# A change to a kernel

A Trainium2 kernel in Tile. Each change is traced through the code before it is run; then its result is given, and at the end why.

## The inputs

The reference program's inputs, by name, type and shape:

~~~text
x: float32 [64, 256, 256]
adj: float32 [64, 256, 256]
L0_gnn_w_se: float32 [3, 256]
L0_gnn_b_se: float32 [3]
L0_gnn_conv1_w: float32 [256, 256, 1]
L0_gnn_bn1_g: float32 [256]
L0_gnn_bn1_b: float32 [256]
L0_gnn_bn1_m: float32 [256]
L0_gnn_bn1_v: float32 [256]
L0_gnn_conv2_w: float32 [256, 256, 17]
L0_gnn_bn2_g: float32 [256]
L0_gnn_bn2_b: float32 [256]
L0_gnn_bn2_m: float32 [256]
L0_gnn_bn2_v: float32 [256]
L0_gnn_w_msg: float32 [256, 256]
L0_gnn_b_msg: float32 [256]
L0_gnn_w_ih: float32 [768, 512]
L0_gnn_b_ih: float32 [768]
L0_gnn_w_hh: float32 [768, 256]
L0_gnn_b_hh: float32 [768]
L1_gnn_W_rel: float32 [256, 256]
L1_gnn_b_rel: float32 [256]
L1_gnn_W_root: float32 [256, 256]
L1_gnn_ln_gamma: float32 [256]
L1_gnn_ln_beta: float32 [256]
~~~

## The kernel

This version passes the check below. Lines that stand in the diff are not repeated here, as marked.

~~~python
import math
from contextlib import ExitStack
import numpy as np
import concourse.bass as bass
import concourse.tile as tile
from concourse import mybir
from concourse.masks import make_identity
from concourse._compat import with_exitstack
F32 = mybir.dt.float32
AF = mybir.ActivationFunctionType
ALU = mybir.AluOpType
P = 128
B, N, D = 64, 256, 256
C = D // P
TAPS, PAD = 17, 8
EPS = 1e-5
R_MSG, R_REL, R_GAMMA, R_BETA, R_IH, R_HH = 0, 256, 512, 768, 1024, 1792
R_ALL = 2560
M, T = 16, 32
BG = 8
NB = B // BG
PI = math.pi
def leaf_angles(phi, m):
# ... lines 24 to 42 stand in the diff
    a = th - PI / 2 if q else th
    return math.tan(a), math.cos(a), q
@with_exitstack
def gnn_two_layers(
    ctx: ExitStack,
    tc: tile.TileContext,
    x: bass.AP,
    adjT: bass.AP,
    w1T: bass.AP,
    w2T: bass.AP,
    wseT: bass.AP,
    wmsgT: bass.AP,
    wihT: bass.AP,
    whhT: bass.AP,
    wrel: bass.AP,
    wroot: bass.AP,
    chan: bass.AP,
    rows: bass.AP,
    bse: bass.AP,
    out: bass.AP,
):
    nc = tc.nc
    const = ctx.enter_context(tc.tile_pool(name="const", bufs=1))
    work = ctx.enter_context(tc.tile_pool(name="work", bufs=2))
    psum = ctx.enter_context(tc.tile_pool(name="psum", bufs=8, space=bass.MemoryType.PSUM))
    def bank(name):
        return psum.tile([P, 512], F32, tag="ps", name=name)
    def stt(o, in0, s, in1, op0=ALU.mult, op1=ALU.add):
        nc.vector.scalar_tensor_tensor(o, in0, s, in1, op0=op0, op1=op1)
    ident = const.tile([P, P], F32)
    make_identity(nc, ident)
    mhalf = const.tile([P, 8], F32)
    nc.vector.memset(mhalf, -0.5)
    ones = const.tile([P, P], F32)
    nc.vector.memset(ones, 1.0)
    tm = tap_matrix()
    tb = np.zeros((2 * TAPS, 2 * NM), np.float32)
    tb[:TAPS, :NM] = tm
    tb[TAPS:, NM:] = tm
    tb_dram = nc.inline_tensor(tb, name="tap_matrix")
    ab = np.zeros((4, 2), np.float32)
    ab[:3, 0] = 1.0
    ab[3, 1] = 1.0
    ab_dram = nc.inline_tensor(ab, name="last_row_one")
    def x_by_tiles(b, q):
        t = work.tile([P, 4, D], F32, tag="xb", name="xb")
        nc.sync.dma_start(
            out=t, in_=x[b * BG:(b + 1) * BG].rearrange("g (t j) d -> (g t) j d", j=M)[:, 4 * q:4 * q + 4, :])
        return t
    def weight(src, k, n, name, eng, at=None):
        t = const.tile([P, k // P, n], F32, name=name) if at is None else at
        eng.dma_start(out=t, in_=src.rearrange("(c p) n -> p c n", p=P))
        return t
    w1 = weight(w1T, D, D, "w1", nc.scalar)
    chan_sb = const.tile([P, 8, C], F32)
    nc.scalar.dma_start(out=chan_sb, in_=chan)
    tap_sb = const.tile([2 * TAPS, 2 * NM], F32)
    nc.scalar.dma_start(out=tap_sb, in_=tb_dram.ap())
    lone = const.tile([4, 2], F32)
    nc.scalar.dma_start(out=lone, in_=ab_dram.ap())
    wms = const.tile([P, C, D + 4], F32)
    nc.vector.memset(wms[:, :, D + 3:], 0.0)
    nc.scalar.dma_start(out=wms[:, :, :D], in_=wmsgT.rearrange("(c p) n -> p c n", p=P))
    nc.scalar.dma_start(out=wms[:, :, D:D + 3], in_=wseT.rearrange("(c p) n -> p c n", p=P))
    bse_row = const.tile([P, 3], F32)
    nc.scalar.dma_start(out=bse_row, in_=bse.rearrange("r o -> o r").to_broadcast([P, 3]))
    bmsg = const.tile([P, D], F32)
    nc.scalar.dma_start(out=bmsg, in_=rows[:, R_MSG:R_MSG + D].to_broadcast([P, D]))
    brel = const.tile([P, D], F32)
    nc.scalar.dma_start(out=brel, in_=rows[:, R_REL:R_REL + D].to_broadcast([P, D]))
    brzn = const.tile([P, 4 * D], F32)
    nc.scalar.dma_start(out=brzn[:, :3 * D], in_=rows[:, R_IH:R_IH + 3 * D].to_broadcast([P, 3 * D]))
    nc.scalar.dma_start(out=brzn[:, 3 * D:], in_=rows[:, R_HH + 2 * D:R_HH + 3 * D].to_broadcast([P, D]))
    bhh = work.tile([P, 2 * D], F32, tag="rz", name="bhh")
    nc.scalar.dma_start(out=bhh, in_=rows[:, R_HH:R_HH + 2 * D].to_broadcast([P, 2 * D]))
    nc.vector.tensor_add(brzn[:, :2 * D], brzn[:, :2 * D], bhh)
    gb = const.tile([P, 2, C], F32)
    nc.scalar.dma_start(out=gb, in_=rows[:, R_GAMMA:R_GAMMA + 2 * D].rearrange("o (v c p) -> p (o v) c", p=P, c=C))
    bn_scale, bn_shift = [], []
    for i in range(2):
        g_, b_, m_, v_ = (chan_sb[:, 4 * i + j, :] for j in range(4))
        sc = const.tile([P, C], F32, name=f"bnsc{i}")
        sh = const.tile([P, C], F32, name=f"bnsh{i}")
        tmp = const.tile([P, C], F32, name=f"bntmp{i}")
        nc.gpsimd.tensor_scalar_add(tmp, v_, EPS)
        nc.gpsimd.tensor_tensor(sc, tmp, mhalf[:, :C], ALU.pow)
        nc.vector.tensor_mul(sc, sc, g_)
        nc.vector.tensor_mul(sh, m_, sc)
        nc.vector.tensor_sub(sh, b_, sh)
        bn_scale.append(sc)
        bn_shift.append(sh)
    bn2_row = const.tile([P, 2, D], F32)
    for i, v in enumerate((bn_scale[1], bn_shift[1])):
        ps = bank("ps_row")
        for c in range(C):
            dg = work.tile([P, P], F32, tag="dg", name="dg", bufs=1)
            nc.vector.tensor_scalar(dg, ident, v[:, c:c + 1], None, ALU.mult)
            nc.tensor.matmul(ps[:, c * P:(c + 1) * P], ones, dg, start=True, stop=True)
# ... lines 141 to 183 stand in the diff
            cs.append(c)
            br, bi = sl(re + k * size + h, h), sl(im + k * size + h, h)
# ... lines 186 to 195 stand in the diff
            while m < n and abs(cs[m] - cs[k]) < 1e-12:
                m += 1
            for base, t in ((re, t_re), (im, t_im)):
                a = halves(base + k * size, m - k, size, False)
# ... lines 200 to 237 stand in the diff
            levels.append([a for p_ in levels[-1] for a in (p_ / 2, p_ / 2 + PI)])
# ... lines 239 to 259 stand in the diff
            for c in range(C):
                ps = bank("ps_xTc")
# ... lines 262 to 267 stand in the diff
                ps = bank("ps_c1")
                for c in range(C):
# ... lines 270 to 366 stand in the diff
                    nc.tensor.transpose(ps[:, j * P:(j + 1) * P], X[:, V + 4 * q + j, o * P:(o + 1) * P], ident)
                pv = ps.rearrange("p (j g t) -> p j g t", j=4, g=BG)
                for h in range(2):
# ... lines 370 to 376 stand in the diff
    whh = weight(whhT, D, 3 * D, "whh", nc.scalar)
    wrr = const.tile([P, C, 2 * D], F32)
    nc.scalar.dma_start(out=wrr[:, :, :D], in_=wrel.rearrange("(c p) n -> p c n", p=P))
# ... lines 380 to 392 stand in the diff
            for n in range(C):
# ... lines 394 to 401 stand in the diff
                nc.tensor.matmul(ps[:, :D + 4], XT[k][:, c, m * P:(m + 1) * P], wms[:, c, :],
                                 start=(c == 0), stop=(c == C - 1))
            nc.vector.tensor_add(st[:, m, 0:3], ps[:, D:D + 3], bse_row)
# ... lines 405 to 430 stand in the diff
        ps = bank("ps_nmp")
        for d in range(C):
            for m in range(C):
# ... lines 434 to 460 stand in the diff
        stt(w, nn, 4.0, w)
        mv = work.tile([P, C, 2], F32, tag="mv", name="mv", bufs=4)
        for n in range(C):
            stats(mv, n, w[:, n, :])
        q = work.tile([P, 2, C], F32, tag="q", name="q", bufs=4)
        nc.gpsimd.tensor_scalar(q[:, 0, :], mv[:, :, 1], 4 * EPS, None, ALU.add)
        nc.gpsimd.tensor_scalar(q[:, 1, :], mv[:, :, 1], 1 + EPS, 4 * EPS * EPS, ALU.mult, ALU.add)
        nc.gpsimd.tensor_tensor(q, q, mhalf[:, :2 * C].rearrange("p (a c) -> p a c", a=2), ALU.pow)
# ... lines 469 to 486 stand in the diff
            for n in range(C):
                q = c * N + n * P
                nc.tensor.transpose(ps[:, q:q + P], H[k][:, n, c * P:(c + 1) * P], ident)
# ... lines 490 to 495 stand in the diff
            ps = bank("ps_out")
            for c in range(C):
# ... lines 498 to 505 stand in the diff
            for m in range(C):
# ... lines 507 to 512 stand in the diff
            stats(mv, n, y[:, n, :])
        q = work.tile([P, C], F32, tag="q3", name="q3", bufs=4)
        sh = work.tile([P, C], F32, tag="sh", name="sh3", bufs=4)
        nc.gpsimd.tensor_scalar(q, mv[:, :, 1], EPS / 4, None, ALU.add)
# ... lines 517 to 580 stand in the diff
           L1_gnn_W_rel, L1_gnn_b_rel, L1_gnn_W_root, L1_gnn_ln_gamma, L1_gnn_ln_beta):
    import concourse.bacc as bacc
    from concourse.bass_utils import run_bass_kernel_spmd
    a = np.asarray
    laid_out = {
        "x": a(x),
        "adjT": a(adj).transpose(0, 2, 1),
        "w1T": a(L0_gnn_conv1_w)[:, :, 0].T,
        "w2T": a(L0_gnn_conv2_w).transpose(1, 2, 0).reshape(C, P, TAPS, D),
        "wseT": a(L0_gnn_w_se).T,
        "wmsgT": a(L0_gnn_w_msg).T,
        "wihT": a(L0_gnn_w_ih).T,
        "whhT": a(L0_gnn_w_hh).T,
        "wrel": a(L1_gnn_W_rel),
        "wroot": a(L1_gnn_W_root),
        "chan": np.stack([a(v).reshape(C, P) for v in (
            L0_gnn_bn1_g, L0_gnn_bn1_b, L0_gnn_bn1_m, L0_gnn_bn1_v,
            L0_gnn_bn2_g, L0_gnn_bn2_b, L0_gnn_bn2_m, L0_gnn_bn2_v)]).transpose(2, 0, 1),
        "rows": np.concatenate([a(v) for v in (
            L0_gnn_b_msg, L1_gnn_b_rel, L1_gnn_ln_gamma, L1_gnn_ln_beta,
            L0_gnn_b_ih, L0_gnn_b_hh)]).reshape(1, R_ALL),
        "bse": a(L0_gnn_b_se).reshape(3, 1),
    }
    nc = bacc.Bacc("TRN2", target_bir_lowering=False, num_devices=1)
    arrays, args = {}, []
    for name, v in laid_out.items():
        v = np.ascontiguousarray(v)
        arrays[f"in_{name}_dram"] = v
        args.append(nc.dram_tensor(f"in_{name}_dram", v.shape, mybir.dt.from_np(v.dtype), kind="ExternalInput").ap())
    args.append(nc.dram_tensor("out_0_dram", (B, N, D), F32, kind="ExternalOutput").ap())
    with tile.TileContext(nc) as tc:
        gnn_two_layers(tc, *args)
    r = run_bass_kernel_spmd(nc, [arrays], core_ids=[0])
    return r.results[0]["out_0_dram"]
~~~

## The check

Each version is built for the chip and then run in the instruction-level simulator with its race detector on. The run must end, and the outputs must be finite and agree with the reference within bounds. A version can fail by a data race, a semaphore race, a deadlock, NaN or inf, wrong values, a read of memory that it has not written, or a refusal by the build. The simulator fills memory that was never written with NaN and refuses most reads of bytes that still belong to an earlier tile. Tile gives a tile its slot at its first write; tiles of one tag take their slots in the order in which the code first writes them, while other ready work may be reordered; a deadlock over slots is found when the kernel is built.

## Change 1, to the kernel above

~~~diff
--- before.py
+++ after.py
@@ -24,19 +24,22 @@
     if m == 1:
         return [phi]
     return leaf_angles(phi / 2, m // 2) + leaf_angles(phi / 2 + PI, m // 2)
-V, U, S, SLOTS = 0, 16, 32, 40
+V, U, S, S2, SLOTS = 0, 16, 32, 40, 48
+HP_LEN = 4 * C * BG * (M + 1)
+PE_WEIGHT = 0.15
+FRONT = 36.0
 LEAVES = [(V + k, V + 8 + k, a) for k, a in enumerate(leaf_angles(PI / 2, 8))]
 LEAVES += [(U + 8 + k, U + 12 + k, a) for k, a in enumerate(leaf_angles(PI / 2, 4))]
 LEAVES += [(U + 4 + k, U + 6 + k, a) for k, a in enumerate(leaf_angles(PI / 2, 2))]
 LEAVES += [(U + 2, U + 3, PI / 2)]
-NM = 3 * len(LEAVES) + 2
+NM = 3 * len(LEAVES) + 3
 def tap_matrix():
     k = np.arange(TAPS)
     cols = []
     for _, _, a in LEAVES:
         c, d = np.cos(k * a) / (T / 2), -np.sin(k * a) / (T / 2)
         cols += [c, d - c, c + d]
-    cols += [np.ones(TAPS) / T, (-1.0) ** k / T]
+    cols += [np.ones(TAPS) / T, (-1.0) ** k / T, np.zeros(TAPS)]
     return np.stack(cols, 1).astype(np.float32)
 def quarter(th):
     q = th >= PI / 2
@@ -141,43 +144,48 @@
         nc.scalar.copy(bn2_row[:, i, :], ps[:, :D])
     w2m = tc.dram_tile([NM, C, P, D], F32, name="w2m")
     def filters():
+        scale = bn2_row[:2 * NM, 0, :].unsqueeze(1).to_broadcast([2 * NM, 2, D])
         for c in range(C):
             for p0 in range(0, P // 2, 8):
                 wt = work.tile([2 * TAPS, 8, D], F32, tag="xc", name="wt", bufs=3)
                 for h in range(2):
                     q = p0 + h * P // 2
-                    nc.sync.dma_start(out=wt[h * TAPS:(h + 1) * TAPS],
-                                      in_=w2T[c, q:q + 8].rearrange("p k o -> k p o"))
+                    src = w2T[c, q:q + 8].rearrange("p k o -> k p o")
+                    nc.sync.dma_start(out=wt[h * TAPS:h * TAPS + 16], in_=src[:16])
+                    nc.sync.dma_start(out=wt[h * TAPS + 16:(h + 1) * TAPS], in_=src[16:])
                 for k in range(0, 8, 4):
                     wo = work.tile([2 * NM, 4, D], F32, tag="rz", name="wo")
                     for j in range(0, 4, 2):
                         ps = bank("ps_w")
                         nc.tensor.matmul(ps[:2 * NM], tap_sb, wt[:, k + j:k + j + 2, :].rearrange("k p o -> k (p o)"),
                                          start=True, stop=True)
-                        nc.vector.tensor_mul(
-                            wo[:, j:j + 2, :], ps[:2 * NM].rearrange("f (p o) -> f p o", p=2),
-                            bn2_row[:2 * NM, 0, :].unsqueeze(1).to_broadcast([2 * NM, 2, D]))
+                        pv, wv = ps[:2 * NM].rearrange("f (p o) -> f p o", p=2), wo[:, j:j + 2, :]
+                        if j == 0:
+                            nc.vector.tensor_mul(wv, pv, scale)
+                        else:
+                            nc.scalar.copy(wv, pv)
+                            nc.gpsimd.tensor_mul(wv, wv, scale)
                     for h in range(2):
                         q = p0 + h * P // 2 + k
-                        nc.scalar.dma_start(out=w2m[:, c, q:q + 4, :], in_=wo[h * NM:(h + 1) * NM])
-                yield
-    X = const.tile([P, SLOTS, D], F32)
-    HP = []
-    for h in range(2):
-        HP.append(const.tile([P, 4, C, BG, M + 1], F32, name=f"hp{h}"))
-        e = 0 if h == 0 else M
-        nc.gpsimd.memset(HP[h][:, :, :, :, e:e + 1], 0.0)
+                        nc.sync.dma_start(out=w2m[:, c, q:q + 4, :], in_=wo[h * NM:(h + 1) * NM])
+                    yield
+    XF = const.tile([P, S2 * D + 2 * HP_LEN], F32)
+    X = XF[:, :SLOTS * D].rearrange("p (s e) -> p s e", e=D)
+    HP = [XF[:, S2 * D + h * HP_LEN:S2 * D + (h + 1) * HP_LEN].rearrange("p (j c g k) -> p j c g k", j=4, c=C, g=BG)
+          for h in range(2)]
     XC = {}
     def sl(a, n, step=1):
         return X[:, a:a + n] if step == 1 else X[:, a:a + (n - 1) * step + 1:step]
+    def cost(n):
+        return 0.15 + 0.265 * n
     def halves(base, n, size, second):
         v = X[:, base:base + n * size].rearrange("p (n s) e -> p n s e", s=size)
         return v[:, :, size // 2:, :] if second else v[:, :, :size // 2, :]
     def temps(a, n, size):
         return X[:, a:a + n * size].rearrange("p (n s) e -> p n s e", s=size)
-    def split(re, im, size, phis):
+    def split(re, im, size, phis, tmp):
         h, n = size // 2, len(phis)
-        t_re, t_im = S, S + n * h
+        t_re, t_im = tmp, tmp + n * h
         cs = []
         for k, phi in enumerate(phis):
             tan, c, turned = quarter(phi / 2)
@@ -186,10 +194,13 @@
             tr, ti = sl(t_re + k * h, h), sl(t_im + k * h, h)
             if turned:
                 stt(tr, br, -tan, bi, op1=ALU.subtract)
+                yield cost(h)
                 stt(ti, bi, -tan, br)
             else:
                 stt(tr, bi, -tan, br)
+                yield cost(h)
                 stt(ti, br, tan, bi)
+            yield cost(h)
         k = 0
         while k < n:
             m = k
@@ -200,38 +211,45 @@
                 b = halves(base + k * size, m - k, size, True)
                 tt = temps(t + k * h, m - k, h)
                 stt(b, tt, -cs[k], a)
+                yield cost((m - k) * h)
                 stt(a, tt, cs[k], a)
+                yield cost((m - k) * h)
             k = m
-    def merge(re, im, size, phis, scales):
+    def merge(re, im, size, phis, scales, tmp, new):
         h, n = size // 2, len(phis)
-        t_re, t_im = S, S + n * h
+        t_re, t_im = tmp, tmp + n * h
         same = all(abs(x0 - x1) < 1e-12 for s0, s1 in scales for x0, x1 in zip(s0, s1))
         for base, t in ((re, t_re), (im, t_im)):
             a, b = halves(base, n, size, False), halves(base, n, size, True)
             tt = temps(t, n, h)
             if same:
                 nc.vector.tensor_sub(tt, a, b)
+                yield cost(n * h)
                 nc.vector.tensor_add(a, a, b)
+                yield cost(n * h)
                 continue
             assert n == 1 and h % 2 == 0
             for j in range(2):
                 rho = scales[0][1][j] / scales[0][0][j]
                 a2, b2 = sl(base + j, h // 2, 2), sl(base + h + j, h // 2, 2)
                 stt(sl(t + j, h // 2, 2), b2, -rho, a2)
+                yield cost(h // 2)
                 stt(a2, b2, rho, a2)
-        new = []
+                yield cost(h // 2)
         for k, phi in enumerate(phis):
             tan, c, turned = quarter(phi / 2)
             hr, hi = sl(re + k * size + h, h), sl(im + k * size + h, h)
             dr, di = sl(t_re + k * h, h), sl(t_im + k * h, h)
             if turned:
                 stt(hr, dr, -tan, di)
+                yield cost(h)
                 stt(hi, di, -tan, dr, op1=ALU.subtract)
             else:
                 stt(hr, di, tan, dr)
+                yield cost(h)
                 stt(hi, dr, -tan, di)
+            yield cost(h)
             new.append(scales[k][0] + [c * s for s in scales[k][0]])
-        return new
     def tree(phi, size):
         levels = [[phi]]
         while size > 2:
@@ -239,21 +257,90 @@
             size //= 2
         return levels
     TREES = [(V, V + 8, 8), (U + 8, U + 12, 4), (U + 4, U + 6, 2)]
-    def split_all(re, im, size):
+    def split_all(re, im, size, tmp):
         for phis in tree(PI / 2, size):
-            split(re, im, size, phis)
+            yield from split(re, im, size, phis, tmp)
             size //= 2
-            yield
-    def merge_all(re, im, size, result):
+    def merge_all(re, im, size, tmp, result):
         levels = tree(PI / 2, size)
         scales = [[1.0] for _ in range(size)]
         s = 2
         for phis in reversed(levels):
-            scales = merge(re, im, s, phis, [(scales[2 * k], scales[2 * k + 1]) for k in range(len(phis))])
+            new = []
+            yield from merge(re, im, s, phis, [(scales[2 * k], scales[2 * k + 1]) for k in range(len(phis))], tmp, new)
+            scales = new
             s *= 2
-            yield
         result.append(scales[0])
+    def butterflies(pairs):
+        for o, a, b, n, add in pairs:
+            (nc.vector.tensor_add if add else nc.vector.tensor_sub)(sl(o, n), sl(a, n), sl(b, n))
+            yield cost(n)
+    def split_u():
+        yield from butterflies([
+            (S2, U, U + 8, 8, True), (U + 8, U, U + 8, 8, False),
+            (U, S2, S2 + 4, 4, True), (U + 4, S2, S2 + 4, 4, False),
+            (S2, U, U + 2, 2, True), (U + 2, U, U + 2, 2, False),
+            (U, S2, S2 + 1, 1, True), (U + 1, S2, S2 + 1, 1, False)])
+        for re, im, size in TREES[:0:-1]:
+            yield from split_all(re, im, size, S2)
+        yield from butterflies([(S2, U + 8, U + 12, 4, True), (S2 + 4, U + 4, U + 6, 2, True),
+                                (S2 + 6, U + 2, U + 3, 1, True)])
+    def load_w(first, n):
+        t = work.tile([P, 3, C, D], F32, tag="w2", name="w2")
+        nc.sync.dma_start(out=t[:, :n], in_=w2m[first:first + n].rearrange("f c p o -> p f c o"))
+        return t
+    def product(ps, slot, w, m):
+        for c in range(C):
+            nc.tensor.matmul(ps, X[:, slot, c * P:(c + 1) * P], w[:, m, c, :], start=(c == 0), stop=(c == C - 1))
+    def products(first, sums):
+        p1, p2, p3 = bank("ps_k1"), bank("ps_k2"), bank("ps_k3")
+        re, im, _ = LEAVES[first]
+        for k in range(2):
+            w = load_w(3 * (first + k), 3)
+            at = slice(k * D, (k + 1) * D)
+            product(p1[:, at], sums + k, w, 0)
+            product(p2[:, at], re + k, w, 1)
+            product(p3[:, at], im + k, w, 2)
+        def take():
+            k1 = sl(sums, 2).rearrange("p s e -> p (s e)")
+            nc.scalar.copy(k1, p1)
+            nc.vector.tensor_sub(sl(re, 2).rearrange("p s e -> p (s e)"), k1, p3)
+            nc.vector.tensor_add(sl(im, 2).rearrange("p s e -> p (s e)"), k1, p2)
+        return take
+    def last_products():
+        w = load_w(3 * 14, 3)
+        wr = load_w(3 * 15, 2)
+        p1, p2, p3 = bank("ps_k1"), bank("ps_k2"), bank("ps_k3")
+        product(p1[:, :D], S2 + 6, w, 0)
+        product(p1[:, D:], U + 2, w, 1)
+        product(p2[:, :D], U + 3, w, 2)
+        product(p3[:, :D], U, wr, 0)
+        product(p3[:, D:], U + 1, wr, 1)
+        def take():
+            nc.scalar.copy(X[:, S2 + 6, :], p1[:, :D])
+            nc.scalar.copy(X[:, U + 1, :], p3[:, D:])
+            nc.vector.tensor_sub(X[:, U + 2, :], X[:, S2 + 6, :], p2[:, :D])
+            nc.vector.tensor_add(X[:, U + 3, :], X[:, S2 + 6, :], p1[:, D:])
+            nc.vector.tensor_add(X[:, U, :], p3[:, :D], bn2_row[:, 1, :])
+        return take
+    def beside(makes, vector, total):
+        spent = 0.0
+        for i, make in enumerate(makes):
+            take = make()
+            yield PE_WEIGHT * 5.2
+            while spent < total * (i + 1) / len(makes):
+                t = next(vector, None)
+                if t is None:
+                    break
+                spent += t
+                yield t
+            take()
+            yield 2 * cost(2)
+        yield from vector
     def conv(b):
+        for h in range(2):
+            e = 0 if h == 0 else M
+            nc.gpsimd.memset(HP[h][:, :, :, :, e:e + 1], 0.0)
         for q in (0, 2, 1, 3):
             xb = x_by_tiles(b, q)
             xTc = work.tile([P, C, 512], F32, tag="xTc", name="xTc", bufs=1)
@@ -262,6 +349,7 @@
                 for j in range(4):
                     nc.tensor.transpose(ps[:, j * P:(j + 1) * P], xb[:, j, c * P:(c + 1) * P], ident)
                 nc.scalar.copy(xTc[:, c, :], ps)
+            yield PE_WEIGHT
             hp = HP[0] if q >= 2 else HP[1]
             at = 1 if q >= 2 else 0
             for o in range(C):
@@ -270,97 +358,40 @@
                     nc.tensor.matmul(ps, w1[:, c, o * P:(o + 1) * P], xTc[:, c, :], start=(c == 0), stop=(c == C - 1))
                 nc.scalar.activation(hp[:, :, o, :, at:at + M], ps.rearrange("p (j g t) -> p j g t", j=4, g=BG),
                                      AF.Relu, bias=bn_shift[0][:, o:o + 1], scale=bn_scale[0][:, o:o + 1])
-            yield
-            r0 = (4 * q + PAD) % M
-            hv = hp.rearrange("p j c g k -> p (j c g) k")
-            for first, op in ((U + r0, ALU.add), (V + r0, ALU.subtract)):
-                nc.vector.tensor_tensor(sl(first, 4).rearrange("p s (r t) -> p (s r) t", t=M),
-                                        hv[:, :, 0:M], hv[:, :, 1:M + 1], op)
-            yield
-        nc.vector.tensor_add(sl(S, 8), sl(U, 8), sl(U + 8, 8))
-        nc.vector.tensor_sub(sl(U + 8, 8), sl(U, 8), sl(U + 8, 8))
-        nc.vector.tensor_add(sl(U, 4), sl(S, 4), sl(S + 4, 4))
-        nc.vector.tensor_sub(sl(U + 4, 4), sl(S, 4), sl(S + 4, 4))
-        yield
-        nc.vector.tensor_add(sl(S, 2), sl(U, 2), sl(U + 2, 2))
-        nc.vector.tensor_sub(sl(U + 2, 2), sl(U, 2), sl(U + 2, 2))
-        nc.vector.tensor_add(sl(U, 1), sl(S, 1), sl(S + 1, 1))
-        nc.vector.tensor_sub(sl(U + 1, 1), sl(S, 1), sl(S + 1, 1))
-        for re, im, size in TREES[::-1]:
-            yield from split_all(re, im, size)
-        nc.vector.tensor_add(sl(S, 8), sl(V, 8), sl(V + 8, 8))
-        yield
-        def load_w(first, n):
-            t = work.tile([P, 3, C, D], F32, tag="w2", name="w2")
-            nc.sync.dma_start(out=t[:, :n], in_=w2m[first:first + n].rearrange("f c p o -> p f c o"))
-            return t
-        def product(ps, slot, w, m):
-            for c in range(C):
-                nc.tensor.matmul(ps, X[:, slot, c * P:(c + 1) * P], w[:, m, c, :], start=(c == 0), stop=(c == C - 1))
-        def products(first, sums):
-            p1, p2, p3 = bank("ps_k1"), bank("ps_k2"), bank("ps_k3")
-            re, im, _ = LEAVES[first]
-            for k in range(2):
-                w = load_w(3 * (first + k), 3)
-                at = slice(k * D, (k + 1) * D)
-                product(p1[:, at], sums + k, w, 0)
-                product(p2[:, at], re + k, w, 1)
-                product(p3[:, at], im + k, w, 2)
-            k1 = sl(sums, 2)
-            nc.scalar.copy(k1.rearrange("p s e -> p (s e)"), p1)
-            nc.vector.tensor_sub(sl(re, 2).rearrange("p s e -> p (s e)"), k1.rearrange("p s e -> p (s e)"), p3)
-            nc.vector.tensor_add(sl(im, 2).rearrange("p s e -> p (s e)"), k1.rearrange("p s e -> p (s e)"), p2)
-        for k in range(0, 8, 2):
-            products(k, S + k)
-            yield
+                yield PE_WEIGHT * 1.7
+            def fold(r0, hp):
+                hv = hp.rearrange("p j c g k -> p (j c g) k")
+                for first, op in ((V + r0, ALU.subtract), (U + r0, ALU.add)):
+                    nc.vector.tensor_tensor(sl(first, 4).rearrange("p s (r t) -> p (s r) t", t=M),
+                                            hv[:, :, 0:M], hv[:, :, 1:M + 1], op)
+                    yield cost(4)
+            yield from fold((4 * q + PAD) % M, hp)
+        yield from split_all(*TREES[0], S)
+        yield from butterflies([(S, V, V + 8, 8, True)])
+        yield from beside([lambda k=k: products(k, S + k) for k in range(0, 8, 2)], split_u(), 22.0)
         scales = []
-        yield from merge_all(*TREES[0], scales)
-        nc.vector.tensor_add(sl(S, 4), sl(U + 8, 4), sl(U + 12, 4))
-        nc.vector.tensor_add(sl(S + 4, 2), sl(U + 4, 2), sl(U + 6, 2))
-        nc.vector.tensor_add(sl(S + 6, 1), sl(U + 2, 1), sl(U + 3, 1))
-        yield
-        for k in range(8, 14, 2):
-            products(k, S + k - 8)
-            yield
-        w = load_w(3 * 14, 3)
-        wr = load_w(3 * 15, 2)
-        p1, p2, p3 = bank("ps_k1"), bank("ps_k2"), bank("ps_k3")
-        product(p1[:, :D], S + 6, w, 0)
-        product(p1[:, D:], U + 2, w, 1)
-        product(p2[:, :D], U + 3, w, 2)
-        product(p3[:, :D], U, wr, 0)
-        product(p3[:, D:], U + 1, wr, 1)
-        nc.scalar.copy(X[:, S + 6, :], p1[:, :D])
-        nc.vector.tensor_sub(X[:, U + 2, :], X[:, S + 6, :], p2[:, :D])
-        nc.vector.tensor_add(X[:, U + 3, :], X[:, S + 6, :], p1[:, D:])
-        nc.vector.tensor_add(X[:, U, :], p3[:, :D], bn2_row[:, 1, :])
-        nc.scalar.copy(X[:, U + 1, :], p3[:, D:])
-        yield
-        yield from merge_all(*TREES[1], scales)
-        yield from merge_all(*TREES[2], scales)
+        yield from beside([lambda k=k: products(k, S2 + k - 8) for k in range(8, 14, 2)] + [last_products],
+                          merge_all(*TREES[0], S, scales), 28.0)
+        yield from merge_all(*TREES[1], S2, scales)
+        yield from merge_all(*TREES[2], S2, scales)
         sv, s8, s4 = scales
-        nc.vector.tensor_add(sl(S, 1), sl(U, 1), sl(U + 1, 1))
-        nc.vector.tensor_sub(sl(S + 1, 1), sl(U, 1), sl(U + 1, 1))
-        nc.vector.tensor_add(sl(U, 2), sl(S, 2), sl(U + 2, 2))
-        nc.vector.tensor_sub(sl(U + 2, 2), sl(S, 2), sl(U + 2, 2))
+        yield from butterflies([(S2, U, U + 1, 1, True), (S2 + 1, U, U + 1, 1, False),
+                                (U, S2, U + 2, 2, True), (U + 2, S2, U + 2, 2, False)])
         for j in range(2):
-            stt(sl(S + j, 2, 2), sl(U + 4 + j, 2, 2), s4[j], sl(U + j, 2, 2))
-            stt(sl(S + 4 + j, 2, 2), sl(U + 4 + j, 2, 2), -s4[j], sl(U + j, 2, 2))
-        yield
+            stt(sl(S2 + j, 2, 2), sl(U + 4 + j, 2, 2), s4[j], sl(U + j, 2, 2))
+            yield cost(2)
+            stt(sl(S2 + 4 + j, 2, 2), sl(U + 4 + j, 2, 2), -s4[j], sl(U + j, 2, 2))
+            yield cost(2)
         for j in range(4):
-            stt(sl(U + j, 2, 4), sl(U + 8 + j, 2, 4), s8[j], sl(S + j, 2, 4))
-            stt(sl(U + 8 + j, 2, 4), sl(U + 8 + j, 2, 4), -s8[j], sl(S + j, 2, 4))
-        yield
+            stt(sl(U + j, 2, 4), sl(U + 8 + j, 2, 4), s8[j], sl(S2 + j, 2, 4))
+            yield cost(2)
+            stt(sl(U + 8 + j, 2, 4), sl(U + 8 + j, 2, 4), -s8[j], sl(S2 + j, 2, 4))
+            yield cost(2)
         for j in range(8):
             stt(sl(V + j, 2, 8), sl(V + j, 2, 8), sv[j], sl(U + j, 2, 8))
-            if j % 4 == 3:
-                yield
-        for q in (0, 2, 1, 3):
-            xb = x_by_tiles(b, q)
-            nc.vector.tensor_add(sl(V + 4 * q, 4), sl(V + 4 * q, 4), xb)
-        yield
+            yield cost(2)
         xcs = [work.tile([P, C, 4, N], F32, tag="xc", name="xc", bufs=3) for _ in range(2)]
-        for q in range(4):
+        def channels(q):
             for o in range(C):
                 ps = bank("ps_xc")
                 for j in range(4):
@@ -370,7 +401,16 @@
                     nc.scalar.activation(
                         xcs[h][:, o].rearrange("p g (t j) -> p j g t", j=M)[:, 4 * q:4 * q + 4],
                         pv[:, :, 4 * h:4 * h + 4, :], AF.Relu)
-            yield
+                yield 1.0
+        before = None
+        for q in range(4):
+            xb = x_by_tiles(b, q)
+            nc.vector.tensor_add(sl(V + 4 * q, 4), sl(V + 4 * q, 4), xb)
+            yield cost(4)
+            if before:
+                yield from before
+            before = channels(q)
+        yield from before
         for g in range(BG):
             XC[b * BG + g] = (xcs[g // 4], g % 4)
     wih = weight(wihT, 2 * D, 3 * D, "wih", nc.scalar)
@@ -380,13 +420,15 @@
     nc.scalar.dma_start(out=wrr[:, :, D:], in_=wroot.rearrange("(c p) n -> p c n", p=P))
     nc.gpsimd.tensor_scalar(wrr, wrr, 0.5, None, ALU.mult)
     nc.gpsimd.tensor_scalar(brel, brel, 0.5, None, ALU.mult)
-    XG, ADJ, XT, NMP, AT, MSG, X1, H = {}, {}, {}, {}, {}, {}, {}, {}
+    XG, ADJ, XT, NMP, AT, MSG, X1, H, ST, RZ, OUTS = ({} for _ in range(11))
     def load(k):
+        if k >= B:
+            return
         XG[k] = work.tile([P, C, D], F32, tag="x", name="x", bufs=3)
         nc.sync.dma_start(out=XG[k], in_=x[k].rearrange("(c p) d -> p c d", p=P))
         ADJ[k] = work.tile([P, C, N], F32, tag="adj", name="adj", bufs=4)
         nc.sync.dma_start(out=ADJ[k], in_=adjT[k].rearrange("(c p) n -> p c n", p=P))
-    def messages(k):
+    def transposes(k):
         XT[k] = work.tile([P, C, N], F32, tag="xT", name="xT", bufs=3)
         ps = bank("ps_xT")
         for c in range(C):
@@ -394,8 +436,9 @@
                 q = c * N + n * P
                 nc.tensor.transpose(ps[:, q:q + P], XG[k][:, n, c * P:(c + 1) * P], ident)
         nc.scalar.copy(XT[k].rearrange("p c n -> p (c n)"), ps)
+    def messages(k):
         MSG[k] = work.tile([P, C, D], F32, tag="msg", name="msg")
-        st = work.tile([P, C, 4], F32, tag="st", name="st")
+        st = work.tile([P, C, 4], F32, tag="st", name="st", bufs=3)
         for m in range(C):
             ps = bank("ps_msg")
             for c in range(C):
@@ -405,26 +448,31 @@
             nc.vector.tensor_add(MSG[k][:, m, :], ps[:, :D], bmsg)
         nc.scalar.activation(MSG[k], MSG[k], AF.Relu)
         sq = work.tile([P, C, 3], F32, tag="sq", name="sq")
-        ns = work.tile([P, C], F32, tag="ns", name="ns")
+        ns = work.tile([P, C], F32, tag="ns", name="ns", bufs=3)
         nc.gpsimd.tensor_mul(sq, st[:, :, 0:3], st[:, :, 0:3])
         nc.gpsimd.tensor_add(ns, sq[:, :, 0], sq[:, :, 1])
         nc.gpsimd.tensor_add(ns, ns, sq[:, :, 2])
         nc.gpsimd.tensor_scalar(st[:, :, 3], ns, -0.5, None, ALU.mult)
         nc.gpsimd.tensor_scalar(ns, ns, -1.0, None, ALU.mult)
-        return st, ns
-    def distances(k, st, ns):
+        ST[k] = (st, ns)
+    def factors(k):
+        st, ns = ST[k]
         ps = bank("ps_sT")
         for m in range(C):
             nc.tensor.transpose(ps[:4, m * P:(m + 1) * P], st[:, m, :], ident)
         lr = work.tile([4, 2, N], F32, tag="lr", name="lr", bufs=1)
         nc.scalar.activation(lr[:, 0, :], ps[:4, :N], AF.Identity, bias=lone[:, 1:2], scale=lone[:, 0:1])
         nc.vector.tensor_copy(lr[:, 1, :], ps[:4, :N])
+        ST[k] = (lr, ns)
+    def distances(k):
+        lr, ns = ST[k]
         AT[k] = work.tile([P, C, N], F32, tag="AT", name="AT")
         ps = bank("ps_dist")
         for m in range(C):
             nc.tensor.matmul(ps[:, m * N:(m + 1) * N], lr[:, 0, m * P:(m + 1) * P], lr[:, 1, :], start=True, stop=True)
         for m in range(C):
             nc.scalar.activation(AT[k][:, m, :], ps[:, m * N:(m + 1) * N], AF.Exp, bias=ns[:, m:m + 1], scale=2.0)
+    def mask(k):
         nc.vector.tensor_mul(AT[k], AT[k], ADJ[k])
     def passing(k):
         NMP[k] = work.tile([P, C, N], F32, tag="nmp", name="nmp")
@@ -434,27 +482,42 @@
                 nc.tensor.matmul(ps[:, d * N:(d + 1) * N], MSG[k][:, m, d * P:(d + 1) * P], AT[k][:, m, :],
                                  start=(m == 0), stop=(m == C - 1))
         nc.scalar.copy(NMP[k].rearrange("p c n -> p (c n)"), ps)
-    def gates(k, n, rz, gn):
+    def inputs(k, n):
         xc, g = XC[k]
         q = slice(n * P, (n + 1) * P)
-        ins = [xc[:, 0, g, q], xc[:, 1, g, q], NMP[k][:, 0, q], NMP[k][:, 1, q]]
-        prz, pn = bank("ps_rz"), bank("ps_n")
+        return q, [NMP[k][:, 0, q], NMP[k][:, 1, q], xc[:, 0, g, q], xc[:, 1, g, q]], (2, 3, 0, 1)
+    def gates_rz(k, n):
+        if n == 0:
+            RZ[k] = (work.tile([P, C, 2 * D], F32, tag="rz", name="rz"),
+                     work.tile([P, C, 2 * D], F32, tag="gn", name="gn"))
+        q, ins, order = inputs(k, n)
+        prz = bank("ps_rz")
         for c in range(C):
             nc.tensor.matmul(prz, XT[k][:, c, q], whh[:, c, 0:2 * D], start=(c == 0), stop=False)
-        for i, t in enumerate(ins):
-            nc.tensor.matmul(prz, t, wih[:, i, 0:2 * D], start=False, stop=(i == 3))
+        for i, t in zip(order, ins):
+            nc.tensor.matmul(prz, t, wih[:, i, 0:2 * D], start=False, stop=(i == 1))
+        rz = RZ[k][0]
+        nc.vector.tensor_add(rz[:, n, :], prz, brzn[:, :2 * D])
+        nc.scalar.activation(rz[:, n, :], rz[:, n, :], AF.Tanh, scale=0.5)
+    def gates_n(k, n):
+        q, ins, order = inputs(k, n)
+        pn = bank("ps_n")
         for c in range(C):
             nc.tensor.matmul(pn[:, D:], XT[k][:, c, q], whh[:, c, 2 * D:], start=(c == 0), stop=(c == C - 1))
-        for i, t in enumerate(ins):
-            nc.tensor.matmul(pn[:, :D], t, wih[:, i, 2 * D:], start=(i == 0), stop=(i == 3))
-        nc.vector.tensor_add(rz[:, n, :], prz, brzn[:, :2 * D])
-        nc.scalar.activation(rz[:, n, :], rz[:, n, :], AF.Tanh, scale=0.5)
-        nc.vector.tensor_add(gn[:, n, :], pn, brzn[:, 2 * D:])
-    def update(k, rz, gn):
+        for j, (i, t) in enumerate(zip(order, ins)):
+            nc.tensor.matmul(pn[:, :D], t, wih[:, i, 2 * D:], start=(j == 0), stop=(j == 3))
+        nc.vector.tensor_add(RZ[k][1][:, n, :], pn, brzn[:, 2 * D:])
+    def stats(mv, k, src):
+        st = work.tile([P, 6], F32, tag="bst", name="bst", bufs=4)
+        nc.vector.bn_stats(st, src)
+        nc.vector.bn_aggr(mv[:, k, :], st)
+    def update(k):
+        rz, gn = RZ[k]
         nn = work.tile([P, C, D], F32, tag="nn", name="nn", bufs=1)
         stt(nn, rz[:, :, :D], 1.0, gn[:, :, D:], op0=ALU.add, op1=ALU.mult)
         stt(nn, nn, 0.5, gn[:, :, :D])
         nc.scalar.activation(nn, nn, AF.Tanh)
+        yield
         w = work.tile([P, C, D], F32, tag="w", name="w", bufs=1)
         nc.vector.tensor_sub(w, XG[k], nn)
         stt(w, rz[:, :, D:], 3.0, w, op0=ALU.add, op1=ALU.mult)
@@ -469,18 +532,16 @@
         sh = work.tile([P, C], F32, tag="sh", name="sh", bufs=4)
         nc.gpsimd.tensor_mul(sh, mv[:, :, 0], q[:, 0, :])
         nc.gpsimd.tensor_scalar(sh, sh, -1.0, None, ALU.mult)
-        H[k] = work.tile([P, C, D], F32, tag="h", name="h")
-        X1[k] = work.tile([P, C, D], F32, tag="x1", name="x1", bufs=3)
+        yield
+        H[k] = work.tile([P, C, D], F32, tag="h", name="h", bufs=1)
+        X1[k] = work.tile([P, C, D], F32, tag="x1", name="x1", bufs=2)
         for n in range(C):
             nc.vector.tensor_scalar(H[k][:, n, :], w[:, n, :], mv[:, n, 0:1], q[:, 1, n:n + 1],
                                     ALU.subtract, ALU.mult)
         for n in range(C):
             nc.scalar.activation(X1[k][:, n, :], w[:, n, :], AF.Identity, bias=sh[:, n:n + 1], scale=q[:, 0, n:n + 1])
-    def stats(mv, k, src):
-        st = work.tile([P, 6], F32, tag="bst", name="bst", bufs=4)
-        nc.vector.bn_stats(st, src)
-        nc.vector.bn_aggr(mv[:, k, :], st)
-    def project(k):
+        yield
+    def transposes_h(k):
         hT = work.tile([P, C, N], F32, tag="hT", name="hT", bufs=1)
         ps = bank("ps_hT")
         for c in range(C):
@@ -490,6 +551,9 @@
         for c in range(C):
             nc.scalar.activation(hT[:, c, :], ps[:, c * N:(c + 1) * N], AF.Identity,
                                  bias=gb[:, 1, c:c + 1], scale=gb[:, 0, c:c + 1])
+        H[k] = hT
+    def project(k):
+        hT = H[k]
         hr = work.tile([P, C, D], F32, tag="hr", name="hr", bufs=1)
         outs = []
         for n in range(C):
@@ -498,8 +562,9 @@
                 nc.tensor.matmul(ps, hT[:, c, n * P:(n + 1) * P], wrr[:, c, :], start=(c == 0), stop=(c == C - 1))
             nc.scalar.copy(hr[:, n, :], ps[:, :D])
             outs.append(ps)
-        return hr, outs
-    def aggregate(k, hr, outs):
+        OUTS[k] = (hr, outs)
+    def aggregate(k):
+        hr, outs = OUTS[k]
         y = work.tile([P, C, D], F32, tag="y", name="y")
         for n in range(C):
             po = outs[n][:, D:]
@@ -507,6 +572,7 @@
                 nc.tensor.matmul(po, ADJ[k][:, m, n * P:(n + 1) * P], hr[:, m, :], start=False, stop=(m == C - 1),
                                  skip_group_check=True)
             nc.vector.tensor_add(y[:, n, :], po, brel)
+        yield
         stt(y, y, 0.0, X1[k], op0=ALU.max, op1=ALU.add)
         mv = work.tile([P, C, 2], F32, tag="mv", name="mv3", bufs=4)
         for n in range(C):
@@ -517,64 +583,101 @@
         nc.gpsimd.tensor_tensor(q, q, mhalf[:, :C], ALU.pow)
         nc.gpsimd.tensor_mul(sh, mv[:, :, 0], q)
         nc.gpsimd.tensor_scalar(sh, sh, -1.0, None, ALU.mult)
+        yield
         for n in range(C):
             nc.scalar.activation(y[:, n, :], y[:, n, :], AF.Identity, bias=sh[:, n:n + 1], scale=q[:, n:n + 1])
         nc.scalar.dma_start(out=out[k].rearrange("(c p) d -> p c d", p=P), in_=y)
-    first = conv(0)
-    fl = filters()
-    for i in range(8):
-        next(first)
-        next(fl, None)
-        next(fl, None)
-    for _ in fl:
-        pass
-    load(0)
-    load(1)
-    pre = messages(0)
-    for _ in first:
-        pass
-    distances(0, *pre)
-    passing(0)
-    n_steps = 0
-    for b in range(NB):
-        coming = conv(b + 1) if b + 1 < NB else iter(())
-        done, steps, points = 0, 60, 4 * BG - 3
-        at = 0
-        def pump():
-            nonlocal done, at
-            at += 1
-            while done < steps * at / points:
-                if next(coming, "end") == "end":
-                    done = 10 ** 9
-                    break
-                done += 1
-        for i in range(BG):
-            k = b * BG + i
-            if k + 2 < B:
+        yield
+    def step(g):
+        if g is not None:
+            next(g, None)
+    with tc.manual_schedule(engines={mybir.EngineType.PE, mybir.EngineType.DVE, mybir.EngineType.Activation,
+                             mybir.EngineType.Pool, mybir.EngineType.SP}):
+        first, total = conv(0), 0.0
+        fl = filters()
+        for i in range(32):
+            next(fl)
+            while total < FRONT * (i + 1) / 32:
+                total += next(first)
+        for _ in fl:
+            pass
+        load(0)
+        load(1)
+        early = [lambda: transposes(0), lambda: messages(0), lambda: transposes(1), lambda: messages(1),
+                 lambda: factors(0), lambda: distances(0), lambda: mask(0), lambda: passing(0)]
+        mark = total
+        for t in first:
+            total += t
+            if early and total > mark + 6.0:
+                mark = total
+                early.pop(0)()
+        for f in early:
+            f()
+        POINTS = 10
+        y_left = None
+        for b in range(NB):
+            coming = conv(b + 1) if b + 1 < NB else iter(())
+            done, at, goal = 0.0, 0, BG * POINTS - 4
+            def pump():
+                nonlocal done, at
+                at += 1
+                while done < total * at / goal:
+                    t = next(coming, None)
+                    if t is None:
+                        done = 1e9
+                    else:
+                        done += t
+            for k in range(b * BG, (b + 1) * BG):
                 load(k + 2)
-            rz = work.tile([P, C, 2 * D], F32, tag="rz", name="rz")
-            gn = work.tile([P, C, 2 * D], F32, tag="gn", name="gn")
-            gates(k, 0, rz, gn)
-            pump()
-            if k + 1 < B:
-                pre = messages(k + 1)
-            gates(k, 1, rz, gn)
-            if k + 1 < B:
-                distances(k + 1, *pre)
-            pump()
-            if k > 0:
-                res = project(k - 1)
-            pump()
-            if k + 1 < B:
-                passing(k + 1)
-            update(k, rz, gn)
-            if k > 0:
-                aggregate(k - 1, *res)
-            pump()
-        for _ in coming:
-            pass
-    res = project(B - 1)
-    aggregate(B - 1, *res)
+                up = update(k)
+                agg = None
+                gates_rz(k, 0)
+                pump()
+                if k + 1 < B:
+                    factors(k + 1)
+                gates_n(k, 0)
+                pump()
+                step(y_left)
+                if k > 0:
+                    transposes_h(k - 1)
+                if k + 1 < B:
+                    distances(k + 1)
+                pump()
+                gates_rz(k, 1)
+                if k + 1 < B:
+                    mask(k + 1)
+                pump()
+                gates_n(k, 1)
+                pump()
+                if k > 0:
+                    project(k - 1)
+                step(up)
+                pump()
+                if k + 2 < B:
+                    transposes(k + 2)
+                step(up)
+                pump()
+                if k + 1 < B:
+                    passing(k + 1)
+                pump()
+                if k > 0:
+                    agg = aggregate(k - 1)
+                step(agg)
+                step(up)
+                pump()
+                if k + 2 < B:
+                    messages(k + 2)
+                step(agg)
+                pump()
+                y_left = agg
+            for _ in coming:
+                pass
+        step(y_left)
+        transposes_h(B - 1)
+        project(B - 1)
+        agg = aggregate(B - 1)
+        for _ in range(3):
+            step(agg)
 def kernel(x, adj, L0_gnn_w_se, L0_gnn_b_se, L0_gnn_conv1_w, L0_gnn_bn1_g, L0_gnn_bn1_b, L0_gnn_bn1_m,
            L0_gnn_bn1_v, L0_gnn_conv2_w, L0_gnn_bn2_g, L0_gnn_bn2_b, L0_gnn_bn2_m, L0_gnn_bn2_v,
            L0_gnn_w_msg, L0_gnn_b_msg, L0_gnn_w_ih, L0_gnn_b_ih, L0_gnn_w_hh, L0_gnn_b_hh,
~~~

### Trace

1. The diff, in order.
- Constants: `S2` is 40 and `SLOTS` is 48. `HP_LEN` is new, and `NM` gains one column.
- `filters`: each wt load is split into two DMAs. Half of the scaling moves to ScalarE plus GpSimd, the w2m stores move to SP, and there is a yield per k.
- `XF` replaces the X and HP tiles.
- `split` and `merge` become generators; they and the tree helpers `split_all` and `merge_all` gain a `tmp` base.
- `products`/`take`, `last_products` and `beside` interleave PE work with DVE work.
- `conv` refills the HP edges on each run, and `channels` lags by one q.
- The graph stages are cut finer. Tags change: st 3, ns 3, h 1, x1 2.
- The driver runs inside `tc.manual_schedule` on five engines.

2. Filter shapes. LEAVES holds 8+4+2+1 = 15, so NM = 3*15+3 = 48. `cols` gives 45+3 = 48 columns, which agrees. `tap_sb` is [34, 96] and `ps[:2 * NM]` has 96 partitions. wt rows are written 0–15, 16, 17–32 and 33, all 34 before the matmul. `load_w(3 * 15, 2)` reads filters 45 and 46; the zero filter 47 is written and never read. `nc.gpsimd.tensor_mul(wv, wv, scale)` has only SBUF operands (wo and bn2_row). That satisfies the Trainium skill's PSUM page, under which GpSimd cannot touch PSUM; the PSUM read is done by `nc.scalar.copy(wv, pv)`.

3. Does X overlap HP? X covers floats 0–12287. `HP[0]` starts at 40*256 = 10240, and HP_LEN is 4*2*8*17 = 1088, so HP covers 10240–12415. XF is 12416 floats, and `HP[1]` ends exactly there. Slots 40–47 (S2) therefore share bytes with HP. The question becomes one of lifetimes. HP is last read by `fold` of q=3. The first S2 write is in `split_u`, after the V split. S2 is last read in the `stt(... s8[j], sl(S2 + j, 2, 4))` group, before the next conv begins. S2 destroys the zero edges, but `conv` repeats the memset of column 0 in HP[0] and column M in HP[1] on every run. All of these accesses go through one tile, so Tile's access history orders the overlaps.

4. Are all slots filled? q = 0, 2, 1, 3 gives r0 = 8, 0, 12, 4, so V and U receive 16 slots each. Both `o` halves and all 16 inner columns of hp are written before each fold. The reversed order of the two folds is harmless: both read hp, and they write different slots.

5. Data through the transform. The V split uses S temporaries with n*h = 4, hence 8 slots, 32–39. S is then V + V+8. Beside it, `split_u` touches only U and S2. Its butterflies repeat the removed sequence with S2 for S, and `TREES[:0:-1]` gives trees 2 and 1. Its last group fills S2+0..3, S2+4..5 and S2+6. Products 8, 10 and 12 read S2+0, +2 and +4, and last_products reads S2+6. `beside` ends with `yield from vector`, so the sums exist before the second `beside`. That one runs the V merge in S and V only. The merges of trees 1 and 2 use S2 after every product has been taken. Scales are appended in the order sv, s8, s4, as unpacked.

6. Could `load_w` be traced before all w2m stores? `filters` yields 2*8*2 = 32 times, each after its stores. conv costs before the first product are as follows. Each q costs 0.15 + 2*0.255 + 2*1.21 = 3.08, so four give 12.32. The split levels cost 7.26, 7.56 and 8.76, together 23.58. The subtotal is 35.90, and the S butterfly adds 2.27, making 38.17. At i = 30 the target is 34.875, below the butterfly. At i = 31 the 32nd `next(fl)` has already run; conv then advances to 38.17 and stops. The stores precede the loads by the loop's own order.

7. With program order on every engine, a slot deadlock needs a first write whose evicted tile is still used by that instruction or later in the code. By tag, at step k:
- x (3): `load(k + 2)` evicts k-1, whose update finished in step k-1.
- adj (4): it evicts k-2, last read by aggregate(k-2) in step k-1.
- xT (3): evicts k-1, done. msg and AT (2) evict tiles consumed by `passing` before this point.
- nmp (2): NMP[k+1] evicts k-1, whose gates are done.
- lr (1): written by factors(k+1), read by distances(k+1) in the same step.
- h (1): H[k] is written by the third `step(up)`, after transposes_h(k-1) read the old tile.
- x1 (2): X1[k] evicts X1[k-2], last read by the second aggregate part in step k-1.
- y (2): the store of y(k-2) is traced by `step(y_left)` before y(k-1) is written.
- hT, hr, w and nn (1): each is consumed within its own step.

8. Tag xc, 3 slots against two tiles per conv. During batch b the old pair is live. The new xcs[0] takes the third slot, and the new xcs[1] needs old xcs[0], last read by gates of graph 3. Those are traced within 40 of the 76 points. `channels` is about 13 cost units at the end of a conv costing far more than 60 (38 already before the products), so its first write comes well past the halfway mark. The slot is free by then.

9. PSUM, 8 banks. A pending `take` holds 3, and `outs` holds 2 from project to the first aggregate part. Every other bank is evacuated in the function that fills it, so at most 6 are live. Banks are drawn from a free pool, so a held bank does not block a younger one.

10. Accumulation flags. In `products` the second half's start=True clears the bank's bits only after the first half's group has finished. The skill's PSUM page says only bits are cleared, not data. In `gates_rz` the order is weights 2, 3, 0, 1, with NMP paired to 2 and 3 and xc to 0 and 1, and stop at i == 1, the last. `gates_n` starts at j = 0. aggregate adds with start=False onto columns whose bits project set, in a bank still held.

11. Generators. update has three parts and three `step(up)` calls; gates_n(k, 1) precedes the first. aggregate has three: two in the step, and the third through `y_left` in the next, with the leftover run after the loop and the last graph stepped three times. There are ten pumps per graph, matching POINTS. For k = 0, messages(1) and transposes(1) are in `early`, which is drained before the loop. XC is set when conv is drained at the end of each batch.

12. Space. XF has 49664 bytes, equal to the old 40960 + 8704. h and x1 each lose 2048; st, ns and tap_sb gain a few dozen. The total falls.

13. Weighing. The riskiest new access is the S2 slots lying over HP. It is closed by the memset inside `conv` and by both views belonging to one tile. The next risk is the strict order under `manual_schedule`, whose internals are not printed; the traced order satisfies every slot. No fault was found, so a pass is forecast.

Verdict before the run: it passes the check (chance of passing: 82 in 100).

### Result

The version passed the check. It also gave the right result on a Trainium2 chip.

## Why change 1 passed

A near version deadlocked:

~~~text
DeadlockException: Deadlock detected!
Tile adj_2191 (needed by I-2192, InstDMACopy from kernel.py::435) is waiting for a slot of tag 'adj' (without tag= or offset=, a tile's tag is its name) of pool 'work' (bufs=4); all of that tag's slots are held by adj_1338, adj_1516, adj_1751, adj_1970.
Tile ps_nmp_2126 (needed by I-2127, InstMatmult from kernel.py::487) is waiting for a slot of tag 'ps' of pool 'psum' (bufs=8); all of that tag's slots are held by ps_k1_2003, ps_k1_2106, ps_k2_2004, ps_k2_2107, ps_k3_2005, ps_k3_2108, ps_out_2066, ps_out_2070.
If the tiles on a line above must be live at the same time, raise bufs= for their tag or give some of them another tag.
[cut]
~~~

From that version to this one:

~~~diff
--- before.py
+++ after.py
@@ -28,5 +28,5 @@
 HP_LEN = 4 * C * BG * (M + 1)
 PE_WEIGHT = 0.15
-FRONT = 42.0
+FRONT = 36.0
 LEAVES = [(V + k, V + 8 + k, a) for k, a in enumerate(leaf_angles(PI / 2, 8))]
 LEAVES += [(U + 8 + k, U + 12 + k, a) for k, a in enumerate(leaf_angles(PI / 2, 4))]
@@ -325,12 +325,8 @@
         return take
     def beside(makes, vector, total):
-        spent, take = 0.0, None
+        spent = 0.0
         for i, make in enumerate(makes):
-            new = make()
+            take = make()
             yield PE_WEIGHT * 5.2
-            if take:
-                take()
-                yield 2 * cost(2)
-            take = new
             while spent < total * (i + 1) / len(makes):
                 t = next(vector, None)
@@ -339,8 +335,7 @@
                 spent += t
                 yield t
-        for t in vector:
-            yield t
-        take()
-        yield 2 * cost(2)
+            take()
+            yield 2 * cost(2)
+        yield from vector
     def conv(b):
         for h in range(2):
~~~

The tightest place is the `ps` tag: eight PSUM banks, served in traced order under `tc.manual_schedule`. Within one step, `project(k - 1)` fills two `ps_out` banks, and only `aggregate` frees them. Between the two come pumps and `passing(k + 1)`, which needs a bank for `ps_nmp`.

In the near version's `beside`, `new = make()` runs before the previous `take()`, so two sets of `ps_k1`, `ps_k2`, `ps_k3` can be live at once. Its message lists exactly that: six `ps_k` banks plus two `ps_out`, eight of eight, with `ps_nmp_2126` waiting. The `take` and `aggregate` that would free banks are traced after it. The `adj_2191` line is likely a consequence: that load needs a slot whose last reader is an `aggregate` behind the stuck `passing`.

Here each `take()` closes its own loop trip before the next `make()`. One set is pending at most: 3 + 2 + 1 = 6 banks. In the first kernel `products` drained its banks before any yield, so no set crossed a pump.

The deciding rule comes from the message and the code: when all eight banks are held, at least one of them must be released by an instruction that does not wait behind the tile requesting a bank.

The trace in hindsight. The forecast was right. Step 9 decided it: "A pending `take` holds 3", `outs` holds 2, one more is being filled, so 6 of 8. The recounts agree: conv cost 38.17 before the first product, `XF` 49664 bytes, ten pumps, goal 76. Step 13 ranked S2 lying over HP as the riskiest access, though the near run shows bank lifetime to be the narrow place; step 9 had already closed that. Steps 7 and 13 rested on the unprinted inside of `manual_schedule`; the build and run settle that doubt for this version, and the chip run gave the right result.

To carry over. When a software-pipelined helper leaves PSUM tiles pending across yields, add its pending banks to those other code holds at each pump, and check that at least one held bank is released by an instruction that does not wait behind the request that would need a ninth bank.
